# First full version: hand-synchronised five-engine kernel for a dense top-2 mixture of experts followed by an fp8-emulating projection with residual

A Trainium2 kernel in raw Bass, reviewed for correctness before it was run.

## The reference

~~~python
import numpy as np
import jax
import jax.numpy as jnp
def _softmax(x, axis=-1):
    return jax.nn.softmax(x, axis=axis)
def _gelu(x):
    return jax.nn.gelu(x, approximate=True)
def _silu(x):
    return jax.nn.silu(x)
def _sigmoid(x):
    return jax.nn.sigmoid(x)
def _layernorm(x, axis=-1, eps=1e-05):
    m = jnp.mean(x, axis=axis, keepdims=True)
    v = jnp.var(x, axis=axis, keepdims=True)
    return (x - m) / jnp.sqrt(v + eps)
def _scatter_add(tgt, idx, src, axis=0):
    return tgt.at[idx].add(src)
def _segment_sum(src, seg, n):
    return jax.ops.segment_sum(src, seg, n)
kernel_name = 'mk_adaln_ffn_d1_seqx_r8_3c47c7'
def setup_inputs(seed: int=0):
    np.random.seed(seed)
    _w = jnp.asarray
    def _rec_inputs():
        import jax
        import jax.numpy as jnp
        _rk = jax.random.key(seed)
        x = -0.0002928 + 1 * jax.random.normal(jax.random.fold_in(_rk, 1), (2, 512, 128), jnp.float32)
        _lenS = 512 - jax.random.randint(jax.random.fold_in(_rk, 7), (2,), 0, max(1, 512 // 4) + 1, jnp.int32)
        _lenS2 = 512 - jax.random.randint(jax.random.fold_in(_rk, 8), (2,), 0, max(1, 512 // 4) + 1, jnp.int32)
        cond_256 = -0.106481 + 1.03144 * jax.random.normal(jax.random.fold_in(_rk, 11), (2, 32), jnp.float32)
        return (x, cond_256)
    x, cond_256 = _rec_inputs()
    def _L0_cond_setup():
        import jax, jax.numpy as jnp
        import numpy as np
        TOP_K = 2
        EPS = 1e-06
        B, S, H, G, E, M = (2, 256, 128, 32, 8, 256)
        key = jax.random.key(seed)
        ks = jax.random.split(key, 16)
        s_h = 1.0 / np.sqrt(H)
        s_g = 1.0 / np.sqrt(G)
        s_m = 1.0 / np.sqrt(M)
        return {'x': jax.random.normal(ks[0], (B, S, H), jnp.float32), 'genre_embed': jax.random.normal(ks[1], (B, 1, G), jnp.float32), 'rms_w': jnp.ones((H,), jnp.float32), 'wg_W': jax.random.normal(ks[2], (H, E), jnp.float32) * s_h, 'wg_b': jnp.zeros((E,), jnp.float32), 'gg_W': jax.random.normal(ks[3], (G, E), jnp.float32) * s_g, 'gg_b': jnp.zeros((E,), jnp.float32), 'W1': jax.random.normal(ks[4], (E, H, M), jnp.float32) * s_h, 'b1': jnp.zeros((E, M), jnp.float32), 'W2': jax.random.normal(ks[5], (E, M, M), jnp.float32) * s_m, 'b2': jnp.zeros((E, M), jnp.float32), 'W3': jax.random.normal(ks[6], (E, M, H), jnp.float32) * s_m, 'b3': jnp.zeros((E, H), jnp.float32)}
    _L0_cond_all = _L0_cond_setup()
    _L0_cond_in = {k: v for k, v in _L0_cond_all.items() if k in ('rms_w', 'wg_W', 'wg_b', 'gg_W', 'gg_b', 'W1', 'b1', 'W2', 'b2', 'W3', 'b3')}
    del _L0_cond_all
    def _L0_ffn_setup():
        import jax, jax.numpy as jnp
        import numpy as np
        FEATURES = 128
        D_IN = 128
        def fp8_gemm_optimized(x, input_scale, kernel, kernel_scale):
            s_in = input_scale[0]
            s_k = kernel_scale[0]
            x_q = (x.astype(jnp.float32) / s_in).astype(jnp.float8_e4m3fn)
            k_q = (kernel.astype(jnp.float32) / s_k).astype(jnp.float8_e4m3fn)
            y = jnp.dot(x_q.astype(jnp.float32), k_q.astype(jnp.float32), preferred_element_type=jnp.float32)
            return y * (s_in * s_k)
        key = jax.random.key(seed)
        kx, kk, kb = jax.random.split(key, 3)
        x = jax.random.normal(kx, (4, 1024, D_IN), dtype=jnp.float32)
        limit = np.sqrt(6.0 / (D_IN + FEATURES)).astype(np.float32)
        kernel = jax.random.uniform(kk, (D_IN, FEATURES), dtype=jnp.float32, minval=-limit, maxval=limit).astype(jnp.bfloat16)
        input_scale = jnp.ones((1,), dtype=jnp.float32)
        kernel_scale = jnp.ones((1,), dtype=jnp.float32)
        bias = jnp.zeros((FEATURES,), dtype=jnp.bfloat16)
        return {'x': x, 'kernel': kernel, 'input_scale': input_scale, 'kernel_scale': kernel_scale, 'bias': bias}
    _L0_ffn_all = _L0_ffn_setup()
    _L0_ffn_in = {k: v for k, v in _L0_ffn_all.items() if k in ('kernel', 'input_scale', 'kernel_scale', 'bias')}
    del _L0_ffn_all
    return {'x': x, 'cond_256': cond_256, 'L0_cond_rms_w': _L0_cond_in['rms_w'], 'L0_cond_wg_W': _L0_cond_in['wg_W'], 'L0_cond_wg_b': _L0_cond_in['wg_b'], 'L0_cond_gg_W': _L0_cond_in['gg_W'], 'L0_cond_gg_b': _L0_cond_in['gg_b'], 'L0_cond_W1': _L0_cond_in['W1'], 'L0_cond_b1': _L0_cond_in['b1'], 'L0_cond_W2': _L0_cond_in['W2'], 'L0_cond_b2': _L0_cond_in['b2'], 'L0_cond_W3': _L0_cond_in['W3'], 'L0_cond_b3': _L0_cond_in['b3'], 'L0_ffn_kernel': _L0_ffn_in['kernel'], 'L0_ffn_input_scale': _L0_ffn_in['input_scale'], 'L0_ffn_kernel_scale': _L0_ffn_in['kernel_scale'], 'L0_ffn_bias': _L0_ffn_in['bias']}
def reference(x, cond_256, L0_cond_rms_w, L0_cond_wg_W, L0_cond_wg_b, L0_cond_gg_W, L0_cond_gg_b, L0_cond_W1, L0_cond_b1, L0_cond_W2, L0_cond_b2, L0_cond_W3, L0_cond_b3, L0_ffn_kernel, L0_ffn_input_scale, L0_ffn_kernel_scale, L0_ffn_bias):
    import jax
    import jax.numpy as jnp
    def _L0_cond_ref(x, genre_embed, rms_w, wg_W, wg_b, gg_W, gg_b, W1, b1, W2, b2, W3, b3):
        import jax, jax.numpy as jnp
        import numpy as np
        TOP_K = 2
        EPS = 1e-06
        E = W1.shape[0]
        var = jnp.mean(x * x, axis=-1, keepdims=True)
        xn = rms_w * (x * jax.lax.rsqrt(var + EPS))
        gate = xn @ wg_W + wg_b + (genre_embed @ gg_W + gg_b)
        gate_w = jax.nn.softmax(gate, axis=-1)
        topk_w, topk_i = jax.lax.top_k(gate_w, TOP_K)
        cw = jnp.sum(jax.nn.one_hot(topk_i, E, dtype=x.dtype) * topk_w[..., None], axis=-2)
        h1 = jax.nn.relu(jnp.einsum('bsh,ehm->bsem', x, W1) + b1)
        h2 = jax.nn.relu(jnp.einsum('bsem,emn->bsen', h1, W2) + b2)
        out_e = jnp.einsum('bsen,enh->bseh', h2, W3) + b3
        return jnp.einsum('bseh,bse->bsh', out_e, cw)
    def _L0_ffn_ref(x, kernel, input_scale, kernel_scale, bias):
        import jax, jax.numpy as jnp
        import numpy as np
        FEATURES = 128
        D_IN = 128
        def fp8_gemm_optimized(x, input_scale, kernel, kernel_scale):
            s_in = input_scale[0]
            s_k = kernel_scale[0]
            x_q = (x.astype(jnp.float32) / s_in).astype(jnp.float8_e4m3fn)
            k_q = (kernel.astype(jnp.float32) / s_k).astype(jnp.float8_e4m3fn)
            y = jnp.dot(x_q.astype(jnp.float32), k_q.astype(jnp.float32), preferred_element_type=jnp.float32)
            return y * (s_in * s_k)
        dtype = jnp.bfloat16
        x = x.astype(dtype)
        orig_shape = x.shape
        x2 = x.reshape(-1, x.shape[-1])
        y = fp8_gemm_optimized(x2, input_scale, kernel, kernel_scale)
        y = y.astype(dtype) + bias
        return y.reshape(orig_shape[:-1] + (FEATURES,))
    x = x + _L0_ffn_ref(_L0_cond_ref(x, cond_256[:, None, :], L0_cond_rms_w, L0_cond_wg_W, L0_cond_wg_b, L0_cond_gg_W, L0_cond_gg_b, L0_cond_W1, L0_cond_b1, L0_cond_W2, L0_cond_b2, L0_cond_W3, L0_cond_b3), L0_ffn_kernel, L0_ffn_input_scale, L0_ffn_kernel_scale, L0_ffn_bias)
    return x
_drawn_inputs = setup_inputs
def setup_inputs(seed=0):
    import zlib
    import numpy as np
    out = dict(_drawn_inputs(seed))
    spreads = {'L0_cond_rms_w': (1.0, 0.2),
     'L0_cond_wg_b': (0.0, 0.1),
     'L0_cond_gg_b': (0.0, 0.1),
     'L0_cond_b1': (0.0, 0.323),
     'L0_cond_b2': (0.0, 0.1),
     'L0_cond_b3': (0.0, 0.1),
     'L0_ffn_bias': (0.0, 0.1)}
    factors = {}
    for name, (base, spread) in spreads.items():
        noise = np.random.default_rng([zlib.crc32(name.encode()), seed]).standard_normal(out[name].shape)
        drawn = base * np.exp(spread * noise) if base else spread * noise
        out[name] = jnp.asarray(drawn.astype(out[name].dtype))
    for name, factor in factors.items():
        out[name] = (out[name] * factor).astype(out[name].dtype)
    return out
~~~

## The kernel

A first version; none has passed the check yet.

The kernel keeps all 1024 tokens on chip as two halves of 512 columns. It streams eight experts through two weight slots, pipelining layer 1, layer 2 and layer 3 over 16 (expert, half) units. Float32 products are formed from three F32R matmuls on high and low parts, and the routing weight is applied to the second hidden layer so that layer 3 accumulates every expert into one PSUM bank per half. The result is rounded to bf16, then to the e4m3 grid by vector arithmetic, multiplied by the quantised kernel, biased in bf16 and added to x.

~~~python
from contextlib import ExitStack
import concourse.bass as bass
from concourse import mybir
from concourse.alu_op_type import AluOpType as ALU
ACT = mybir.ActivationFunctionType
AX = mybir.AxisListType
F32 = mybir.dt.float32
F32R = mybir.dt.float32r
BF16 = mybir.dt.bfloat16
I32 = mybir.dt.int32
P = 128
EPS = 1e-6
EXPONENT_BITS = 0x7F800000
F8_LEAST_NORMAL = 2.0 ** -6
F8_ROUNDER = 1.5 * 2.0 ** 20
F8_OVERFLOW = 7.3e35
def adaln_ffn(nc, x, cond, rms_w, wg_W, wg_b, gg_W, gg_b, W1, b1, W2, b2, W3, b3,
              ffn_kernel, input_scale, kernel_scale, ffn_bias, out):
    B, S, H = x.shape
    E, _, M = W1.shape
    G = gg_W.shape[0]
    T = B * S // P
    HT = T // 2
    N = HT * P
    MT = M // P
    U = 2 * E
    PB = P // B
    assert (H, B, MT, N, G, E) == (P, 2, 2, 512, 32, 8)
    LOOP_FROM, LOOP_TURNS = 2, 3
    LOOP_END = LOOP_FROM + 4 * LOOP_TURNS
    x_tokens = x.rearrange("b (q t) h -> (b q) t h", t=T)
    out_tokens = out.rearrange("b (q t) h -> (b q) t h", t=T)
    def steps(engine, first, last, body):
        for s in range(first, LOOP_FROM):
            body(s, s % 4)
        with engine.Fori(0, LOOP_TURNS) as i:
            for j in range(4):
                body(LOOP_FROM + j + i * 4, (LOOP_FROM + j) % 4)
        for s in range(LOOP_END, last + 1):
            body(s, s % 4)
    def wait(engine, sem, value):
        if not isinstance(value, int) or value > 0:
            engine.wait_ge(sem, value)
    with ExitStack() as ctx:
        def sb(name, shape, dt):
            return ctx.enter_context(nc.sbuf_tensor(name, shape, dt))
        def sem(name):
            return ctx.enter_context(nc.semaphore(name))
        x_tok = sb("x_tok", [P, T, H], F32)
        x_hi = sb("x_hi", [P, 2, N], F32R)
        x_lo = sb("x_lo", [P, 2, N], F32R)
        ident = sb("ident", [P, P], F32)
        w_raw = [sb("w1_raw", [P, 2, 1, M], F32), sb("w2_raw", [P, 2, MT, M], F32), sb("w3_raw", [P, 2, MT, H], F32)]
        w_hi = [sb("w1_hi", [P, 2, 1, M], F32R), sb("w2_hi", [P, 2, MT, M], F32R), sb("w3_hi", [P, 2, MT, H], F32R)]
        w_lo = [sb("w1_lo", [P, 2, 1, M], F32R), sb("w2_lo", [P, 2, MT, M], F32R), sb("w3_lo", [P, 2, MT, H], F32R)]
        bias_rows = sb("bias_rows", [2 * E * MT, P], F32)
        bias_cols = sb("bias_cols", [P, 2, E, MT], F32)
        bias_slot = sb("bias_slot", [P, 2, 2, MT], F32)
        b3_sb = sb("b3_sb", [E, H], F32)
        h1 = sb("h1", [P, 2, MT, N], F32)
        h1_hi = sb("h1_hi", [P, 2, MT, N], F32R)
        h1_lo = sb("h1_lo", [P, 2, MT, N], F32R)
        h2 = sb("h2", [P, 2, MT, N], F32)
        h2_cw = sb("h2_cw", [P, 2, MT, N], F32)
        h2_hi = sb("h2_hi", [P, 2, MT, N], F32R)
        h2_lo = sb("h2_lo", [P, 2, MT, N], F32R)
        x_sq = sb("x_sq", [P, T, H], F32)
        sum_sq = sb("sum_sq", [P, T], F32)
        var_eps = sb("var_eps", [P, T], F32)
        minus_half = sb("minus_half", [P, T], F32)
        inv_rms = sb("inv_rms", [P, T], F32)
        rms_col = sb("rms_col", [P, 1], F32)
        wg_raw = sb("wg_raw", [P, E], F32)
        wg_scaled = sb("wg_scaled", [P, E], F32)
        wg_hi = sb("wg_hi", [P, E], F32R)
        wg_lo = sb("wg_lo", [P, E], F32R)
        condT = sb("condT", [G, B], F32)
        genre_lhs = sb("genre_lhs", [G + 2, P], F32)
        genre_rhs = sb("genre_rhs", [G + 2, E], F32)
        gate_bias = sb("gate_bias", [P, E], F32)
        order = sb("order", [P, T, E], F32)
        logits = sb("logits", [P, T, E], F32)
        shifted = sb("shifted", [P, T, E], F32)
        top = sb("top", [P, T], F32)
        prob = sb("prob", [P, T, E], F32)
        prob_sum = sb("prob_sum", [P, T], F32)
        prob_inv = sb("prob_inv", [P, T], F32)
        best = sb("best", [P, T], F32)
        ties = sb("ties", [P, T, E], F32)
        first_of = sb("first_of", [P, T], F32)
        chosen1 = sb("chosen1", [P, T, E], F32)
        chosen2 = sb("chosen2", [P, T, E], F32)
        rest = sb("rest", [P, T, E], F32)
        cw = sb("cw", [P, T, E], F32)
        cw_T = sb("cw_T", [E, T * P], F32)
        cw_row = sb("cw_row", [1, E, T * P], F32)
        cw_bc = sb("cw_bc", [P, E, T * P], F32)
        s_in = sb("s_in", [P, 1], F32)
        s_k = sb("s_k", [P, 1], F32)
        s_hi = sb("s_hi", [P, 2], F32R)
        s_lo = sb("s_lo", [P, 2], F32)
        s_inv = sb("s_inv", [P, 2], F32)
        s_inv_neg = sb("s_inv_neg", [P, 2], F32)
        s_both = sb("s_both", [P, 1], F32)
        k_raw = sb("k_raw", [P, H], BF16)
        k_q = sb("k_q", [P, H], BF16)
        bias_bc = sb("bias_bc", [P, H], BF16)
        cond_out = sb("cond_out", [P, 2, N], BF16)
        cond_q = sb("cond_q", [P, 2, N], BF16)
        q_t = sb("q_t", [P, N], BF16)
        q_e = sb("q_e", [P, N], F32)
        q_e2 = sb("q_e2", [P, N], F32)
        q_v = sb("q_v", [P, N], F32)
        q_m = sb("q_m", [P, N], I32)
        q_r = sb("q_r", [P, N], F32)
        q_s = sb("q_s", [P, N], F32)
        q_f = sb("q_f", [P, N], BF16)
        q_nan = sb("q_nan", [P, N], BF16)
        y_bf = sb("y_bf", [P, 2, N], BF16)
        y_biased = sb("y_biased", [P, 2, N], BF16)
        y_out = sb("y_out", [P, 2, N], F32)
        def bank(name):
            return ctx.enter_context(nc.psum_tensor(name, [P, N], F32))
        acc = [bank("acc0"), bank("acc1")]
        z1 = [bank("z1_0"), bank("z1_1")]
        z2 = [bank("z2_0"), bank("z2_1")]
        misc = [bank("misc0"), bank("misc1")]
        x_loaded = [sem("x_loaded0"), sem("x_loaded1")]
        w_loaded = [[sem(f"w{l + 1}_loaded{p}") for p in range(2)] for l in range(3)]
        gate_w_loaded = sem("gate_w_loaded")
        genre_loaded = sem("genre_loaded")
        bias_loaded = sem("bias_loaded")
        b3_loaded = sem("b3_loaded")
        ffn_loaded = sem("ffn_loaded")
        ffn_bias_loaded = sem("ffn_bias_loaded")
        zeroed = sem("zeroed")
        ident_ready = sem("ident_ready")
        consts_ready = sem("consts_ready")
        genre_lhs_ready = sem("genre_lhs_ready")
        xT_ready = sem("xT_ready")
        x_hi_ready = sem("x_hi_ready")
        x_lo_ready = sem("x_lo_ready")
        x_sq_ready = sem("x_sq_ready")
        var_ready = sem("var_ready")
        inv_rms_ready = sem("inv_rms_ready")
        wg_split = sem("wg_split")
        gate_bias_ps = sem("gate_bias_ps")
        bias_cols_ps = sem("bias_cols_ps")
        logits_ps = sem("logits_ps")
        shifted_ready = sem("shifted_ready")
        prob_ready = sem("prob_ready")
        cw_ready = sem("cw_ready")
        cwT_ps = sem("cwT_ps")
        cwT_ready = sem("cwT_ready")
        cw_row_loaded = sem("cw_row_loaded")
        cw_bc_ready = sem("cw_bc_ready")
        w_hi_ready = [sem(f"w{l + 1}_hi_ready") for l in range(3)]
        w_lo_ready = [sem(f"w{l + 1}_lo_ready") for l in range(3)]
        bias_slot_ready = sem("bias_slot_ready")
        z1_ready = sem("z1_ready")
        z2_ready = sem("z2_ready")
        acc_added = sem("acc_added")
        h1_ready = sem("h1_ready")
        h1_hi_ready = sem("h1_hi_ready")
        h1_lo_ready = sem("h1_lo_ready")
        h2_ready = sem("h2_ready")
        h2_scaled = sem("h2_scaled")
        h2_hi_ready = sem("h2_hi_ready")
        h2_lo_ready = sem("h2_lo_ready")
        dve_chain = sem("dve_chain")
        k_q_ready = sem("k_q_ready")
        cond_out_ready = sem("cond_out_ready")
        cond_q_ready = sem("cond_q_ready")
        y_ps = sem("y_ps")
        y_bf_ready = sem("y_bf_ready")
        y_out_ready = sem("y_out_ready")
        stored = sem("stored")
        block = ctx.enter_context(nc.Block())
        @block.sync
        def _(sp):
            def load_weights(l, expert, slot):
                W = (W1, W2, W3)[l]
                src = W[bass.ds(expert, 1), :, :] if not isinstance(expert, int) else W[expert:expert + 1, :, :]
                sp.dma_start(w_raw[l][:, slot, :, :], src.rearrange("e (k p) n -> p (e k) n", p=P))\
                    .then_inc(w_loaded[l][slot], 16)
            sp.dma_start(x_tok[:, 0:HT, :], x_tokens[:, 0:HT, :]).then_inc(x_loaded[0], 16)
            load_weights(0, 0, 0)
            sp.dma_start(x_tok[:, HT:T, :], x_tokens[:, HT:T, :]).then_inc(x_loaded[1], 16)
            load_weights(1, 0, 0)
            load_weights(2, 0, 0)
            for l in range(3):
                load_weights(l, 1, 1)
            sp.wait_ge(cwT_ready, 2)
            sp.dma_start(cw_row[0:1, :, :], cw_T[:, :]).then_inc(cw_row_loaded, 16)
            with sp.Fori(0, (E - 2) // 2) as i:
                for slot in range(2):
                    for l in range(3):
                        sp.wait_ge(w_lo_ready[l], i * 2 + (slot + 1))
                        load_weights(l, i * 2 + (2 + slot), slot)
            for h in range(2):
                sp.wait_ge(y_out_ready, h + 1)
                sp.dma_start(out_tokens[:, h * HT:(h + 1) * HT, :],
                             y_out[:, h, :].rearrange("p (t f) -> p t f", f=H)).then_inc(stored, 16)
            sp.wait_ge(stored, 32)
        @block.gpsimd
        def _(pool):
            pool.memset(ident[:, :], 0.0).then_inc(zeroed, 1)
            pool.wait_ge(zeroed, 1)
            pool.affine_select(out=ident[:, :], in_=ident[:, :], compare_op=ALU.not_equal, fill=1.0, base=0,
                               pattern=[[-1, P]], channel_multiplier=1).then_inc(ident_ready, 1)
            pool.memset(genre_lhs[:, :], 1.0).then_inc(consts_ready, 1)
            pool.memset(minus_half[:, :], -0.5).then_inc(consts_ready, 1)
            for e in range(E):
                pool.memset(order[:, :, e:e + 1], float(E - e)).then_inc(consts_ready, 1)
            def low_part(l, expert, slot):
                pool.wait_ge(w_hi_ready[l], expert + 1)
                pool.tensor_tensor(w_lo[l][:, slot, :, :], w_raw[l][:, slot, :, :],
                                   w_hi[l][:, slot, :, :].bitcast(F32), ALU.subtract).then_inc(w_lo_ready[l], 1)
            low_part(0, 0, 0)
            for h in range(2):
                pool.wait_ge(x_loaded[h], 16)
                part = x_tok[:, h * HT:(h + 1) * HT, :]
                pool.tensor_tensor(x_sq[:, h * HT:(h + 1) * HT, :], part, part, ALU.mult).then_inc(x_sq_ready, 1)
            low_part(1, 0, 0)
            pool.wait_ge(consts_ready, 2)
            pool.wait_ge(var_ready, 1)
            pool.tensor_tensor(inv_rms[:, :], var_eps[:, :], minus_half[:, :], ALU.pow).then_inc(inv_rms_ready, 1)
            def step(r, k):
                if r % 2 == 0:
                    for l in range(2):
                        low_part(l, k + 1, 1 - r // 2)
                else:
                    low_part(2, k, r // 2)
            step(0, 0)
            step(1, 0)
            pool.wait_ge(cw_row_loaded, 16)
            for e in range(E):
                pool.partition_broadcast(cw_bc[:, e, :], cw_row[0:1, e, :], P).then_inc(cw_bc_ready, 1)
            with pool.Fori(0, LOOP_TURNS) as i:
                for j in range(4):
                    step((LOOP_FROM + j) % 4, i * 2 + (LOOP_FROM + j) // 2)
            low_part(2, E - 1, (E - 1) % 2)
        @block.scalar
        def _(act):
            act.dma_start(wg_raw[:, :], wg_W).then_inc(gate_w_loaded, 16)
            act.dma_start(rms_col[:, :], rms_w.rearrange("(p o) -> p o", o=1)).then_inc(gate_w_loaded, 16)
            act.dma_start(bias_rows[0:E * MT, :], b1.rearrange("e (m p) -> (e m) p", p=P)).then_inc(bias_loaded, 16)
            act.dma_start(bias_rows[E * MT:2 * E * MT, :], b2.rearrange("e (m p) -> (e m) p", p=P)).then_inc(bias_loaded, 16)
            act.dma_start(condT[:, :], cond.rearrange("b g -> g b"), allow_slow_non_contiguous=True).then_inc(genre_loaded, 16)
            act.dma_start(genre_rhs[0:G, :], gg_W).then_inc(genre_loaded, 16)
            act.dma_start(genre_rhs[G:G + 1, :], wg_b.rearrange("(o e) -> o e", o=1)).then_inc(genre_loaded, 16)
            act.dma_start(genre_rhs[G + 1:G + 2, :], gg_b.rearrange("(o e) -> o e", o=1)).then_inc(genre_loaded, 16)
            act.dma_start(b3_sb[:, :], b3).then_inc(b3_loaded, 16)
            act.dma_start(k_raw[:, :], ffn_kernel).then_inc(ffn_loaded, 16)
            act.dma_start(s_in[:, :], input_scale.partition_broadcast(P)).then_inc(ffn_loaded, 16)
            act.dma_start(s_k[:, :], kernel_scale.partition_broadcast(P)).then_inc(ffn_loaded, 16)
            act.dma_start(bias_bc[:, :], ffn_bias.partition_broadcast(P)).then_inc(ffn_bias_loaded, 16)
            def high_part(l, expert, expert_div, slot):
                act.wait_ge(w_loaded[l][slot], (expert_div + 1) * 16)
                if not isinstance(expert, int) or expert >= 2:
                    used, per_expert, before = ((z1_ready, 2 * MT, 0), (z2_ready, 2 * MT, 0), (acc_added, 2, 2))[l]
                    act.wait_ge(used, (expert - 1) * per_expert + before)
                act.activation(w_hi[l][:, slot, :, :], w_raw[l][:, slot, :, :], ACT.Copy).then_inc(w_hi_ready[l], 1)
            def relu(z, ready, layer, m, u, r, to, done):
                act.wait_ge(ready, u * 2 + (m + 1))
                act.activation(to[:, r % 2, m, :], z[m][:, :], ACT.Relu,
                               bias=bias_slot[:, r // 2, layer, m:m + 1]).then_inc(done, 1)
            def step(s, r, layer1=True, layer2=True, k=None):
                if layer1:
                    u, ur = s + 1, (r + 1) % 4
                    act.wait_ge(bias_slot_ready, k1(u, k, r))
                    wait(act, h1_lo_ready, u - 1)
                    for m in range(MT):
                        relu(z1, z1_ready, 0, m, u, ur, h1, h1_ready)
                    act.wait_ge(h1_ready, u * 2 + 2)
                    wait(act, z2_ready, u * 2 - 2)
                    act.activation(h1_hi[:, ur % 2, :, :], h1[:, ur % 2, :, :], ACT.Copy).then_inc(h1_hi_ready, 1)
                if layer2:
                    wait(act, h2_scaled, s - 1)
                    for m in range(MT):
                        relu(z2, z2_ready, 1, m, s, r, h2, h2_ready)
            def k1(u, k, r):
                return k + 1 if r % 2 == 0 else k + 2
            def weights_due(r, k):
                if r % 2 == 0:
                    for l in range(2):
                        high_part(l, k + 1, due_div(k, r, 1), 1 - r // 2)
                else:
                    high_part(2, k, due_div(k, r, 0), r // 2)
            def due_div(k, r, ahead):
                if isinstance(k, int):
                    return (k + ahead) // 2
                return k_half[0] + (r // 2 + ahead) // 2
            k_half = [0]
            high_part(0, 0, 0, 0)
            for h in range(2):
                act.wait_ge(xT_ready, h + 1)
                act.activation(x_hi[:, h, :], misc[h][:, :], ACT.Copy).then_inc(x_hi_ready, 1)
            high_part(1, 0, 0, 0)
            act.wait_ge(bias_slot_ready, 1)
            for m in range(MT):
                relu(z1, z1_ready, 0, m, 0, 0, h1, h1_ready)
            act.wait_ge(h1_ready, 2)
            act.activation(h1_hi[:, 0, :, :], h1[:, 0, :, :], ACT.Copy).then_inc(h1_hi_ready, 1)
            act.wait_ge(shifted_ready, 1)
            act.activation(prob[:, :, :], shifted[:, :, :], ACT.Exp).then_inc(prob_ready, 1)
            for s in range(2):
                step(s, s, k=0)
                weights_due(s, 0)
            with act.Fori(0, LOOP_TURNS) as i:
                for j in range(4):
                    s = LOOP_FROM + j
                    k = i * 2 + s // 2
                    k_half[0] = i + s // 4
                    step(i * 4 + s, s % 4, k=k)
                    weights_due(s % 4, k)
            step(U - 2, (U - 2) % 4, k=E - 1)
            high_part(2, E - 1, (E - 1) // 2, (E - 1) % 2)
            step(U - 1, (U - 1) % 4, layer1=False, k=E - 1)
            for h in range(2):
                act.wait_ge(acc_added, U + 1 + h)
                act.activation(cond_out[:, h, :], acc[h][:, :], ACT.Copy).then_inc(cond_out_ready, 1)
            for h in range(2):
                act.wait_ge(y_ps, h + 1)
                act.activation(y_bf[:, h, :], misc[h][:, :], ACT.Copy, scale=s_both[:, 0:1]).then_inc(y_bf_ready, 1)
        @block.vector
        def _(dve):
            count = [0]
            def link(instruction):
                count[0] += 1
                instruction.then_inc(dve_chain, 1)
                dve.wait_ge(dve_chain, count[0])
            def per_token(v):
                return v[:, :].unsqueeze(2).to_broadcast([P, T, E])
            def quantise(src, dst, scale, w, done):
                t, e, e2, v, m, rr, sm, f, nan = (a[:, 0:w] for a in (q_t, q_e, q_e2, q_v, q_m, q_r, q_s, q_f, q_nan))
                c = slice(scale, scale + 1)
                link(dve.tensor_scalar(t, src, s_inv[:, c], None, ALU.mult))
                link(dve.scalar_tensor_tensor(e, t, s_hi[:, c].bitcast(F32), src, ALU.mult, ALU.subtract))
                link(dve.scalar_tensor_tensor(e2, t, s_lo[:, c], e, ALU.mult, ALU.add))
                link(dve.scalar_tensor_tensor(v, e2, s_inv_neg[:, c], t, ALU.mult, ALU.add))
                link(dve.tensor_scalar(m, v.bitcast(I32), EXPONENT_BITS, None, ALU.bitwise_and))
                link(dve.tensor_scalar(rr, m.bitcast(F32), F8_LEAST_NORMAL, F8_ROUNDER, ALU.max, ALU.mult))
                link(dve.tensor_tensor(sm, v, rr, ALU.add))
                link(dve.tensor_tensor(f, sm, rr, ALU.subtract))
                link(dve.tensor_scalar(nan, f, F8_OVERFLOW, 0.0, ALU.mult, ALU.mult))
                dve.tensor_tensor(dst, f, nan, ALU.add).then_inc(done, 1)
            dve.wait_ge(gate_w_loaded, 32)
            link(dve.tensor_scalar(wg_scaled[:, :], wg_raw[:, :], rms_col[:, 0:1], None, ALU.mult))
            link(dve.tensor_copy(wg_hi[:, :], wg_scaled[:, :]))
            dve.tensor_tensor(wg_lo[:, :], wg_scaled[:, :], wg_hi[:, :].bitcast(F32), ALU.subtract).then_inc(wg_split, 1)
            for h in range(2):
                dve.wait_ge(x_hi_ready, h + 1)
                dve.tensor_tensor(x_lo[:, h, :], misc[h][:, :], x_hi[:, h, :].bitcast(F32), ALU.subtract)\
                    .then_inc(x_lo_ready, 1)
            dve.wait_ge(x_sq_ready, 2)
            link(dve.reduce_sum(sum_sq[:, :], x_sq[:, :, :], AX.X))
            dve.tensor_scalar(var_eps[:, :], sum_sq[:, :], 1.0 / H, EPS, ALU.mult, ALU.add).then_inc(var_ready, 1)
            dve.wait_ge(consts_ready, 2)
            dve.wait_ge(genre_loaded, 64)
            for b in range(B):
                dve.tensor_copy(genre_lhs[0:G, b * PB:(b + 1) * PB], condT[:, b:b + 1].to_broadcast([G, PB]))\
                    .then_inc(genre_lhs_ready, 1)
            dve.wait_ge(bias_cols_ps, 1)
            link(dve.tensor_copy(bias_cols[:, :, :, :].rearrange("p l e m -> p (l e m)"), z2[0][:, 0:2 * E * MT]))
            def load_bias_slot(expert, slot):
                src = bias_cols[:, :, bass.ds(expert, 1), :] if not isinstance(expert, int) else bias_cols[:, :, expert:expert + 1, :]
                dve.tensor_scalar(bias_slot[:, slot, :, :], src.rearrange("p l o m -> p l (o m)"), 1.0, None, ALU.mult)\
                    .then_inc(bias_slot_ready, 1)
            load_bias_slot(0, 0)
            dve.wait_ge(gate_bias_ps, 1)
            link(dve.tensor_copy(gate_bias[:, :], z2[1][:, 0:E]))
            dve.wait_ge(inv_rms_ready, 1)
            dve.wait_ge(logits_ps, 1)
            link(dve.tensor_tensor(logits[:, :, :], acc[0][:, 0:T * E].rearrange("p (t e) -> p t e", e=E),
                                   per_token(inv_rms), ALU.mult))
            link(dve.tensor_tensor(logits[:, :, :], logits[:, :, :],
                                   gate_bias[:, :].unsqueeze(1).to_broadcast([P, T, E]), ALU.add))
            link(dve.reduce_max(top[:, :], logits[:, :, :], AX.X))
            dve.tensor_tensor(shifted[:, :, :], logits[:, :, :], per_token(top), ALU.subtract).then_inc(shifted_ready, 1)
            def h1_low(u, half):
                dve.wait_ge(h1_hi_ready, u + 1)
                dve.tensor_tensor(h1_lo[:, half, :, :], h1[:, half, :, :], h1_hi[:, half, :, :].bitcast(F32),
                                  ALU.subtract).then_inc(h1_lo_ready, 1)
            h1_low(0, 0)
            dve.wait_ge(prob_ready, 1)
            dve.wait_ge(consts_ready, 2 + E)
            link(dve.reduce_sum(prob_sum[:, :], prob[:, :, :], AX.X))
            link(dve.reciprocal(prob_inv[:, :], prob_sum[:, :]))
            def choose(of, chosen):
                link(dve.reduce_max(best[:, :], of[:, :, :], AX.X))
                link(dve.tensor_tensor(ties[:, :, :], of[:, :, :], per_token(best), ALU.is_equal))
                link(dve.tensor_tensor(ties[:, :, :], ties[:, :, :], order[:, :, :], ALU.mult))
                link(dve.reduce_max(first_of[:, :], ties[:, :, :], AX.X))
                link(dve.tensor_tensor(chosen[:, :, :], ties[:, :, :], per_token(first_of), ALU.is_equal))
            choose(prob, chosen1)
            link(dve.scalar_tensor_tensor(rest[:, :, :], chosen1[:, :, :], -2.0, prob[:, :, :], ALU.mult, ALU.add))
            choose(rest, chosen2)
            link(dve.tensor_tensor(chosen1[:, :, :], chosen1[:, :, :], chosen2[:, :, :], ALU.add))
            link(dve.tensor_tensor(cw[:, :, :], prob[:, :, :], chosen1[:, :, :], ALU.mult))
            dve.tensor_tensor(cw[:, :, :], cw[:, :, :], per_token(prob_inv), ALU.mult).then_inc(cw_ready, 1)
            load_bias_slot(1, 1)
            h1_low(1, 1)
            for h in range(2):
                dve.wait_ge(cwT_ps, h + 1)
                dve.tensor_copy(cw_T[:, h * N:(h + 1) * N], misc[h][0:E, :]).then_inc(cwT_ready, 1)
            dve.wait_ge(ffn_loaded, 48)
            for c, s in enumerate((s_in, s_k)):
                dve.tensor_copy(s_hi[:, c:c + 1], s[:, :])
                link(dve.reciprocal(s_inv[:, c:c + 1], s[:, :]))
                dve.tensor_tensor(s_lo[:, c:c + 1], s[:, :], s_hi[:, c:c + 1].bitcast(F32), ALU.subtract)
                link(dve.tensor_scalar(s_inv_neg[:, c:c + 1], s_inv[:, c:c + 1], -1.0, None, ALU.mult))
            link(dve.tensor_tensor(s_both[:, :], s_in[:, :], s_k[:, :], ALU.mult))
            quantise(k_raw[:, :], k_q[:, :], 1, H, k_q_ready)
            def step(s, r, k, layer1=True, layer2=True):
                if layer1:
                    if r % 2 == 0:
                        wait(dve, h2_ready, k * 4)
                        load_bias_slot(k + 1, 1 - r // 2)
                    h1_low(s + 1, (r + 1) % 2)
                if layer2:
                    u, half = s - 1, (r + 1) % 2
                    dve.wait_ge(h2_ready, u * 2 + 2)
                    expert = k if r % 2 else k - 1
                    if isinstance(expert, int):
                        dve.wait_ge(cw_bc_ready, expert + 1)
                        mix = cw_bc[:, expert:expert + 1, half * N:(half + 1) * N]
                    else:
                        dve.wait_ge(cw_bc_ready, expert + 1)
                        mix = cw_bc[:, bass.ds(expert, 1), half * N:(half + 1) * N]
                    dve.tensor_tensor(h2_cw[:, half, :, :], h2[:, half, :, :], mix.to_broadcast([P, MT, N]),
                                      ALU.mult).then_inc(h2_scaled, 1)
                    dve.wait_ge(h2_scaled, u + 1)
                    if not isinstance(u, int) or u >= 2:
                        dve.wait_ge(acc_added, u + 1)
                    dve.tensor_copy(h2_hi[:, half, :, :], h2_cw[:, half, :, :]).then_inc(h2_hi_ready, 1)
                    dve.wait_ge(h2_hi_ready, u + 1)
                    dve.tensor_tensor(h2_lo[:, half, :, :], h2_cw[:, half, :, :], h2_hi[:, half, :, :].bitcast(F32),
                                      ALU.subtract).then_inc(h2_lo_ready, 1)
            step(1, 1, 0)
            with dve.Fori(0, LOOP_TURNS) as i:
                for j in range(4):
                    s = LOOP_FROM + j
                    step(i * 4 + s, s % 4, i * 2 + s // 2)
            h1_low(U - 1, 1)
            step(U - 2, (U - 2) % 4, E - 1, layer1=False)
            step(U - 1, (U - 1) % 4, E - 1, layer1=False)
            step(U, U % 4, E, layer1=False)
            for h in range(2):
                dve.wait_ge(cond_out_ready, h + 1)
                quantise(cond_out[:, h, :], cond_q[:, h, :], 0, N, cond_q_ready)
            dve.wait_ge(ffn_bias_loaded, 16)
            for h in range(2):
                dve.wait_ge(y_bf_ready, h + 1)
                link(dve.tensor_tensor(y_biased[:, h, :].rearrange("p (t f) -> p t f", f=H),
                                       y_bf[:, h, :].rearrange("p (t f) -> p t f", f=H),
                                       bias_bc[:, :].unsqueeze(1).to_broadcast([P, HT, H]), ALU.add))
                dve.tensor_tensor(y_out[:, h, :], y_biased[:, h, :],
                                  x_tok[:, h * HT:(h + 1) * HT, :].rearrange("p t f -> p (t f)"), ALU.add)\
                    .then_inc(y_out_ready, 1)
        @block.tensor
        def _(pe):
            pe.wait_ge(ident_ready, 1)
            for h in range(2):
                pe.wait_ge(x_loaded[h], 16)
                for c in range(HT):
                    last = pe.transpose(misc[h][:, c * P:(c + 1) * P], x_tok[:, h * HT + c, :], ident[:, :])
                last.then_inc(xT_ready, 1)
            pe.wait_ge(bias_loaded, 32)
            nb = 2 * E * MT
            pe.transpose(z2[0][:, 0:nb], bias_rows[:, :], ident[0:nb, 0:nb]).then_inc(bias_cols_ps, 1)
            pe.wait_ge(genre_lhs_ready, 2)
            pe.matmul(z2[1][:, 0:E], genre_lhs[:, :], genre_rhs[:, :], start=True, stop=True).then_inc(gate_bias_ps, 1)
            pe.wait_ge(wg_split, 1)
            pe.wait_ge(x_lo_ready, 2)
            for c in range(T):
                hi = x_hi[:, c // HT, (c % HT) * P:(c % HT + 1) * P]
                lo = x_lo[:, c // HT, (c % HT) * P:(c % HT + 1) * P]
                for n, (a, b) in enumerate(((hi, wg_hi), (hi, wg_lo), (lo, wg_hi))):
                    last = pe.matmul(acc[0][:, c * E:(c + 1) * E], a, b[:, :], start=n == 0, stop=n == 2)
            last.then_inc(logits_ps, 1)
            def products(bank, parts, start, stop):
                n, passes = 0, 3 * len(parts)
                for wh, wl, mh, ml in parts:
                    for a, b in ((wh, mh), (wh, ml), (wl, mh)):
                        last = pe.matmul(bank, a, b, start=start and n == 0, stop=stop and n == passes - 1)
                        n += 1
                return last
            def layer1(u, r, expert):
                slot, half = r // 2, r % 2
                if half == 0:
                    pe.wait_ge(w_lo_ready[0], expert + 1)
                for m in range(MT):
                    wait(pe, h1_ready, u * 2 + (m - 1))
                    cols = slice(m * P, (m + 1) * P)
                    products(z1[m][:, :], [(w_hi[0][:, slot, 0, cols], w_lo[0][:, slot, 0, cols],
                                            x_hi[:, half, :], x_lo[:, half, :])], True, True).then_inc(z1_ready, 1)
            def layer2(u, r, expert):
                slot, half = r // 2, r % 2
                if half == 0:
                    pe.wait_ge(w_lo_ready[1], expert + 1)
                pe.wait_ge(h1_lo_ready, u + 1)
                for m in range(MT):
                    wait(pe, h2_ready, u * 2 + (m - 1))
                    cols = slice(m * P, (m + 1) * P)
                    products(z2[m][:, :], [(w_hi[1][:, slot, k, cols], w_lo[1][:, slot, k, cols],
                                            h1_hi[:, half, k, :], h1_lo[:, half, k, :]) for k in range(MT)],
                             True, True).then_inc(z2_ready, 1)
            def layer3(u, r, expert, stop=False):
                slot, half = r // 2, r % 2
                if half == 0:
                    pe.wait_ge(w_lo_ready[2], expert + 1)
                pe.wait_ge(h2_lo_ready, u + 1)
                products(acc[half][:, :], [(w_hi[2][:, slot, k, :], w_lo[2][:, slot, k, :],
                                            h2_hi[:, half, k, :], h2_lo[:, half, k, :]) for k in range(MT)],
                         False, stop).then_inc(acc_added, 1)
            pe.wait_ge(x_lo_ready, 1)
            layer1(0, 0, 0)
            layer1(1, 1, 0)
            pe.wait_ge(bias_slot_ready, 1)
            layer2(0, 0, 0)
            pe.wait_ge(cw_ready, 1)
            for h in range(2):
                for c in range(HT):
                    last = pe.transpose(misc[h][0:E, c * P:(c + 1) * P], cw[:, h * HT + c, :], ident[:, :])
                last.then_inc(cwT_ps, 1)
            layer1(2, 2, 1)
            layer2(1, 1, 0)
            pe.wait_ge(b3_loaded, 16)
            for h in range(2):
                pe.wait_ge(cwT_ready, h + 1)
                pe.matmul(acc[h][:, :], b3_sb[:, :], cw_T[:, h * N:(h + 1) * N], start=True, stop=False)\
                    .then_inc(acc_added, 1)
            with pe.Fori(0, LOOP_TURNS) as i:
                for j in range(4):
                    s = LOOP_FROM + j
                    layer1(i * 4 + (s + 1), (s + 1) % 4, i * 2 + (s + 1) // 2)
                    layer2(i * 4 + s, s % 4, i * 2 + s // 2)
                    layer3(i * 4 + (s - 2), (s - 2) % 4, i * 2 + (s - 2) // 2)
            layer1(U - 1, (U - 1) % 4, E - 1)
            layer2(U - 2, (U - 2) % 4, E - 1)
            layer3(U - 4, (U - 4) % 4, E - 2)
            layer2(U - 1, (U - 1) % 4, E - 1)
            layer3(U - 3, (U - 3) % 4, E - 2)
            layer3(U - 2, (U - 2) % 4, E - 1, stop=True)
            layer3(U - 1, (U - 1) % 4, E - 1, stop=True)
            pe.wait_ge(k_q_ready, 1)
            for h in range(2):
                pe.wait_ge(cond_q_ready, h + 1)
                for c in range(HT):
                    last = pe.matmul(misc[h][:, c * P:(c + 1) * P], cond_q[:, h, c * P:(c + 1) * P], k_q[:, :],
                                     start=True, stop=True)
                last.then_inc(y_ps, 1)
INPUTS = ["x", "cond_256", "L0_cond_rms_w", "L0_cond_wg_W", "L0_cond_wg_b", "L0_cond_gg_W", "L0_cond_gg_b",
          "L0_cond_W1", "L0_cond_b1", "L0_cond_W2", "L0_cond_b2", "L0_cond_W3", "L0_cond_b3",
          "L0_ffn_kernel", "L0_ffn_input_scale", "L0_ffn_kernel_scale", "L0_ffn_bias"]
def kernel(**inputs):
    import numpy as np
    import concourse.bacc as bacc
    from concourse.bass_utils import run_bass_kernel_spmd
    nc = bacc.Bacc("TRN2", target_bir_lowering=False, num_devices=1)
    arrays, args = {}, []
    for name in INPUTS:
        a = np.ascontiguousarray(inputs[name])
        arrays[f"in_{name}_dram"] = a
        args.append(nc.dram_tensor(f"in_{name}_dram", a.shape, mybir.dt.from_np(a.dtype), kind="ExternalInput").ap())
    args.append(nc.dram_tensor("out_0_dram", inputs["x"].shape, F32, kind="ExternalOutput").ap())
    adaln_ffn(nc, *args)
    r = run_bass_kernel_spmd(nc, [arrays], core_ids=[0])
    return r.results[0]["out_0_dram"]
~~~

## The check

The check is the build for the chip, then a run in the instruction-level simulator with its race detector on. The run must end, and the outputs must be finite and agree with the reference within bounds. The ways it can end:

A. it passes
B. a data race: two accesses to the same memory (SBUF, PSUM or DRAM) that nothing orders, a PSUM bank conflict among them
C. a semaphore race: a wait that different increments can meet, or an increment or clear that is not ordered with a wait and can change what the wait sees
D. deadlock or hang: instructions wait on each other for ever, whether the build finds the cycle, the simulator stops, or the run times out
E. NaN or inf turns up in an output or on the way
F. wrong values: finite, but they differ from the reference by more than the check allows
G. a read of memory that was never written or still holds another tile's data, or an access out of bounds
H. the build refuses the kernel: no space, an operand or instruction that the hardware rules do not allow, or a check of the builder such as low-precision accumulation
I. the chip stops the program with an error

## The review, before the run

**Counts over the loop.** Static steps 0–1, three turns of steps 2–5, and a tail cover units 0–15 on each engine.
- PE runs layer 1 for 0–2, 3–14, 15, layer 2 for 0–1, 2–13, 14–15, and layer 3 for 0–11, 12–15.
- `acc_added` ends at 2 + 16 = 18. ACT waits `U + 1 + h`, that is 17 and 18, exactly the last additions to `acc[0]` and `acc[1]`.
- `bias_slot_ready` ends at 8, and the last ACT wait is `k + 1 = 8`.
- `w_loaded[2][1]` receives experts 1, 3, 5, 7, which is 64. The tail wait is `(3 + 1) * 16`.
- `due_div` equals `(k + ahead) // 2` at all four values of `r`.

**Weight slots.** The reload waits for `w_lo_ready[l]`, which follows both readers of `w_raw`. ACT overwrites `w_hi` only after `(expert - 1) * per_expert + before`, so PE has finished expert − 2. Pool writes `w_lo` after `w_hi_ready`. Safe.

**Hidden buffers.**
- `h1`: ACT waits `h1_lo_ready` ≥ u−1, so DVE has left that half.
- `h1_hi` and `h1_lo`: ACT waits `z2_ready` ≥ 2u−2, and DVE inherits this through `h1_hi_ready`.
- `h2`: ACT waits `h2_scaled` ≥ s−1.
- `h2_hi` and `h2_lo`: DVE waits `acc_added` ≥ u+1, which is the two b3 matmuls plus units 0 to u−2.
- `bias_slot`: rewritten after `h2_ready` ≥ 4k, when expert k−1 has left layer 2.

**PSUM.** Eight [128, 512] float32 tensors fill the eight banks.
- The doubtful reuse is `z2[1]`. `pe.wait_ge(bias_slot_ready, 1)` does not cover the `gate_bias` copy, because DVE does that copy after `load_bias_slot(0, 0)`. However, `layer2(0, 0, 0)` also waits `h1_lo_ready` ≥ 1, and `h1_low(0, 0)` comes after the linked copy. Closed.
- `acc[0]` holds logits, then the b3 seed. The seed waits `cwT_ready`, after the logits are read.
- `misc` is reused after `x_lo_ready` ≥ 2 and again after `cwT_ready`.
- Each accumulator's group opens with a full-width b3 matmul with `start=True`, so later F32R matmuls add. This matches the PSUM page of the Trainium skill on written bits.

**Same-engine hazards.** Dependent DVE instructions use `link` or wait on their own semaphore. `s_hi` and `s_lo` carry no increment, but a later linked instruction on the same queue covers each. ACT waits `h1_ready` before reading `h1`. Pool waits `zeroed` and `consts_ready`.

**Deadlock.** At step s, DVE needs ACT's layer-2 result of unit s−1. That needs PE's step s−1, which needs `h1_low` from DVE's step s−2. Pool's broadcasts wait for `cw_row`, which needs only `cwT_ready`. The preceding `low_part(2, 0, 0)` needs ACT's step 1, which needs nothing from the broadcasts. No cycle found.

**Semaphore races.** Loads that share a semaphore are awaited at their full sum (32, 64, 48). Each weight slot has its own semaphore and one load in flight.

**Space and shapes.** About 201,400 bytes per partition against roughly 213,000 usable, the figure in the SBUF page of the Trainium skill. Bias rows, column order and token layout agree. Every dynamic expert index stays at or below 7.

**Numerics.** The rounder `1.5 * 2**20` times the exponent gives an ulp of 2^(e−3), and the 2^-6 floor gives the 2^-9 subnormal step. At f = 448 the overflow product stays finite, so the added term is 0; 480 gives NaN as e4m3fn does. The residual terms cover F32R loss to about float32. A few fp8 ties may flip, with small effect.

**Least trust.** `sp.dma_start(cw_row[0:1, :, :], cw_T[:, :])` pairs [1, 8, 1024] with [8, 1024]. Element counts agree but ranks do not, and a strict builder could refuse it. The next doubts are `ACT.Copy` with a per-partition `scale`, Pool `pow`, and `partition_broadcast`. No line of the kernel can close these.

A 0.69, B 0.05, C 0.03, D 0.03, E 0.01, F 0.05, G 0.02, H 0.11, I 0.01

Forecast: A

## The result

The version passed the check.

## Why

The run passed, so the build took every operand and the race detector found no unordered pair in it. The orderings below are read from the code; the slips are derived and not run.

**Banks used for two purposes.** `z2[1]` first holds the gate bias. On PE, `pe.wait_ge(bias_slot_ready, 1)` comes before the DVE copy of that bank and does not protect it. The protection is `pe.wait_ge(h1_lo_ready, u + 1)` in `layer2`, because on DVE the linked copy into `gate_bias` precedes `h1_low(0, 0)`. Moving `h1_low(0, 0)` above that copy would let layer 2 overwrite columns 0 to 7 before they are read. `acc[0]` is seeded only after `cwT_ready`, long after its logits are read.

**The offset of two in `acc_added`.** The b3 matmuls raise this semaphore twice before any layer 3 unit. Before unit u rewrites `h2_hi`, unit u−2 must be finished, which takes 2 + (u−1) = u+1 additions. The line `dve.wait_ge(acc_added, u + 1)` asks for exactly that. A wait for u would, by its own count, leave unit u−2 possibly still reading. For `w_hi[2]` the offset is the last entry of `(acc_added, 2, 2)`. With 0 there, the wait by its own count would cover neither unit of expert−2.

**Weight slots.** SP reloads after `w_lo_ready[l]`, and Pool raises it only after waiting for `w_hi_ready[l]`, so both readers of `w_raw` are done. Each slot has its own load semaphore, with one load in flight.

**Waits inside loops.** `link` counts in Python, so its wait value is a constant. It is never called inside a `Fori` body. There the waits carry the trip, as in `dve.wait_ge(h2_scaled, u + 1)`. A `link` in the body would repeat one constant on every turn while the semaphore kept rising, and from the second turn the wait would order nothing.

**Shared scratch.** The last instruction of `quantise` reads `q_f` and `q_nan` and is not linked. The next call first writes `q_t` and reaches `q_f` only after several linked instructions, so the read is over by then.

**Space.** About 201,000 of roughly 213,000 bytes per partition are used. Giving the nine quantiser buffers one copy per half would add 15,360 bytes and exceed that limit.

**Numbers.** The rounder makes the addition's step 2^(e−3), which is the e4m3 step, and the floor 2^-6 fixes the subnormal step at 2^-9. The floor is used: kernel entries are uniform within about ±0.153, so about a tenth lie below 0.0156 in magnitude. The tie at 464 goes to 448, whose product with `F8_OVERFLOW` stays finite.

**What the pass does not settle.** Both scales are drawn as ones and receive no spread, so `s_lo` is zero, `e` and `e2` vanish, and the corrected division is effectively untested. No NaN may turn up in an output or on the way, so no overflow to NaN occurred in the quantiser and that branch is untested. Nothing printed says whether a tie in the top-2 choice occurred. The margin on the outputs is not shown, nor whether all three F32R products are needed. The DMA between unequal ranks, the per-partition scale on `ACT.Copy`, Pool's `pow` and `partition_broadcast` were accepted, and the outputs agreed within bounds.

## On a chip

The ScalarE page of the Trainium skill gives up to 187 ULP of error for `exp` over [-10, 10], computed from the tables, so a near tie among the routing weights could be chosen differently from the reference on a chip. How closely the simulator follows the chip in that function, in F32R rounding, in the reciprocal and in Pool's `pow` is shown by nothing here. No chip run is shown.

## The review in hindsight

The forecast was right. The deciding step was to take each reused buffer to a counted wait: the `z2[1]` paragraph rejected the wait that looked protective, `pe.wait_ge(bias_slot_ready, 1)`, and found the real one through `h1_lo_ready`. Counting "the two b3 matmuls plus units 0 to u−2" did the same for `h2_hi` and `h2_lo`.

Two steps were thinner than their wording. "Dependent DVE instructions use `link` or wait on their own semaphore" does not say that `link` never appears inside a `Fori` body, and its constant count makes that essential. The numerics paragraph does not mention that unit scales leave the quantiser's division correction idle.

The place of least trust, the DMA between [1, 8, 1024] and [8, 1024], was a question about the builder. The review rightly said that no line of the kernel could close it, and the run did.

## What to carry to other kernels

In hand-synchronised pipelines, write each wait as the number of increments that must have happened, including those from setup work such as a seed matmul, and compare it with the code. When a PSUM bank serves two purposes, find the wait that follows the last reader; a nearby wait on the same engine pair may be too early. A helper that counts waits in Python belongs outside dynamic loops. Check which branches the drawn inputs reach before taking a pass as proof of them.
